# A change to a kernel

A Trainium2 kernel in raw Bass. Each change is traced through the code before it is run; then its result is given, and at the end why.

## The inputs

From the reference program:

~~~python
kernel_name = 'mk_adj_preln_d1_adj_r2_99bdff'
_drawn_inputs = setup_inputs
def setup_inputs(seed: int=0):
    np.random.seed(seed)
    _w = jnp.asarray
    def _rec_inputs():
        import jax
        import jax.numpy as jnp
        _gk = jax.random.key(seed)
        x = 7.22e-05 + 1 * jax.random.normal(jax.random.fold_in(_gk, 1), (16, 512, 512), jnp.float32)
        _a = jax.random.bernoulli(jax.random.fold_in(_gk, 2), 0.00390625, (16, 512, 512))
        _a = jnp.logical_or(_a, jnp.swapaxes(_a, -1, -2))
        _a = jnp.logical_or(_a, jnp.eye(512, dtype=bool))
        adj = _a.astype(jnp.int32)
        return (x, adj)
    x, adj = _rec_inputs()
    def _L0_gnn_setup():
        import jax, jax.numpy as jnp
        import numpy as np
        import math
        D_MODEL = 512
        N_HEADS = 16
        D_HEAD = D_MODEL // N_HEADS
        B, S = (4, 1024)
        key = jax.random.key(seed)
        ks = jax.random.split(key, 10)
        x = jax.random.normal(ks[0], (B, S, D_MODEL), dtype=jnp.float32)
        mask = jax.random.randint(ks[1], (B, S, S), 0, 2, dtype=jnp.int32)
        eye = jnp.eye(S, dtype=jnp.int32)[None]
        mask = jnp.maximum(mask, eye)
        std = 1.0 / math.sqrt(D_MODEL)
        Wq = jax.random.normal(ks[2], (D_MODEL, D_MODEL), dtype=jnp.float32) * std
        Wk = jax.random.normal(ks[3], (D_MODEL, D_MODEL), dtype=jnp.float32) * std
        Wv = jax.random.normal(ks[4], (D_MODEL, D_MODEL), dtype=jnp.float32) * std
        Wo = jax.random.normal(ks[5], (D_MODEL, D_MODEL), dtype=jnp.float32) * std
        bq = jnp.zeros((D_MODEL,), dtype=jnp.float32)
        bk = jnp.zeros((D_MODEL,), dtype=jnp.float32)
        bv = jnp.zeros((D_MODEL,), dtype=jnp.float32)
        bo = jnp.zeros((D_MODEL,), dtype=jnp.float32)
        return {'x': x, 'mask': mask, 'Wq': Wq, 'bq': bq, 'Wk': Wk, 'bk': bk, 'Wv': Wv, 'bv': bv, 'Wo': Wo, 'bo': bo}
    _L0_gnn_all = _L0_gnn_setup()
    _L0_gnn_in = {k: v for k, v in _L0_gnn_all.items() if k in ('Wq', 'bq', 'Wk', 'bk', 'Wv', 'bv', 'Wo', 'bo')}
    del _L0_gnn_all
    return {'x': x, 'adj': adj, 'L0_gnn_Wq': _L0_gnn_in['Wq'], 'L0_gnn_bq': _L0_gnn_in['bq'], 'L0_gnn_Wk': _L0_gnn_in['Wk'], 'L0_gnn_bk': _L0_gnn_in['bk'], 'L0_gnn_Wv': _L0_gnn_in['Wv'], 'L0_gnn_bv': _L0_gnn_in['bv'], 'L0_gnn_Wo': _L0_gnn_in['Wo'], 'L0_gnn_bo': _L0_gnn_in['bo']}
def setup_inputs(seed=0):
    import zlib
    import numpy as np
    out = dict(_drawn_inputs(seed))
    spreads = {'L0_gnn_bq': (0.0, 0.645),
     'L0_gnn_bk': (0.0, 0.8),
     'L0_gnn_bv': (0.0, 0.1),
     'L0_gnn_bo': (0.0, 0.1)}
    factors = {}
    for name, (base, spread) in spreads.items():
        noise = np.random.default_rng([zlib.crc32(name.encode()), seed]).standard_normal(out[name].shape)
        drawn = base * np.exp(spread * noise) if base else spread * noise
        out[name] = jnp.asarray(drawn.astype(out[name].dtype))
    for name, factor in factors.items():
        out[name] = (out[name] * factor).astype(out[name].dtype)
    return out
~~~

## The kernel

This version passes the check below. Parts that the changes do not touch are left out, as marked.

~~~python
from contextlib import ExitStack
import concourse.bass as bass
from concourse import mybir
ALU = mybir.AluOpType
ACT = mybir.ActivationFunctionType
F32 = mybir.dt.float32
F32R = mybir.dt.float32r
BF16 = mybir.dt.bfloat16
I32 = mybir.dt.int32
P = 128
HEADS = 16
GROUP = 4
NT = 4
SLOTS = 64
# ... lines 15 to 21 stand in the diff
P_RING = 8
VECTOR_MASKED = (1, 3, 5, 7)
# ... lines 24 to 30 stand in the diff
RING = []
# ... lines 32 to 37 stand in the diff
def attention_block(nc, x, adj, Wq, bq, Wk, bk, Wv, bv, Wo, bo, out):
    B, S, D = x.shape
    DH = D // HEADS
    SCALE = float(DH) ** -0.5
    assert S == NT * P and D == NT * P and DH * GROUP == P
    x_rows = x.rearrange("b (t p) d -> (b t) p d", p=P)
    adj_rows = adj.rearrange("b (t p) d -> (b t) p d", p=P)
    out_rows = out.rearrange("b (t p) d -> (b t) p d", p=P)
    with ExitStack() as ctx:
        def sb(name, shape, dt):
            return ctx.enter_context(nc.sbuf_tensor(name, shape, dt))
        def sem(name):
            return ctx.enter_context(nc.semaphore(name))
        w_hi = {n: sb(f"w{n}_hi", [P, NT, D], F32R) for n in "qkvo"}
        w_lo = {n: sb(f"w{n}_lo", [P, NT, D], F32R) for n in "qkvo"}
        hT_hi = sb("hT_hi", [P, NT, S], F32R)
        hT_lo = sb("hT_lo", [P, NT, S], F32R)
        q_stack = sb("q_stack", [STACK + 2, NT, GROUP, S], F32R)
        k_stack = sb("k_stack", [STACK + 2, NT, GROUP, S], F32R)
        v_sb = sb("v_sb", [P, 2, NT, D], F32)
        oT_hi = sb("oT_hi", [P, NT, S], F32R)
        oT_lo = sb("oT_lo", [P, NT, S], F32R)
        x_tile = sb("x_tile", [P, 2, D], F32)
        adj_tile = sb("adj_tile", [P, S], I32)
        bias_q = sb("bias_q", [P, NT, S], BF16)
        bias_k = sb("bias_k", [P, NT, S], BF16)
        probs = sb("probs", [P, P_RING, S], F32)
        part_hi = sb("part_hi", [P, 2, S], F32R)
        part_lo = sb("part_lo", [P, 2, S], F32R)
        y_tile = sb("y_tile", [P, 2, D], F32)
        cols = sb("cols", [P, 3 * NT + 1], F32)
        bq_col, bk_col, bv_col = (cols[:, NT * i:NT * i + NT] for i in range(3))
        minus_half = cols[:, 3 * NT:3 * NT + 1]
        bo_row = sb("bo_row", [P, D], F32)
        ident = sb("ident", [P, P], F32)
        ident_b = ident[:].bitcast(BF16).rearrange("p (q two) -> p q two", two=2)[:, :, 1]
        stats = sb("stats", [P, 6], F32)
        mean_var = sb("mean_var", [P, 2, 2], F32)
# ... lines 76 to 79 left out
        c_parts = sb("c_parts", [P, 2, 16], F32R)
        c_rows = sb("c_rows", [32, P], F32R)
        ps1 = ctx.enter_context(nc.psum_tensor("ps1", [P, 3, S], F32))
# ... lines 83 to 91 stand in the diff
        y_in = [sem("y_in0"), sem("y_in1")]
        y_out = [sem("y_out0"), sem("y_out1")]
        stack_in = {"q": sem("q_stack_in"), "k": sem("k_stack_in")}
        c_in = sem("c_in")
        stats_done, aggr_done = sem("stats_done"), sem("aggr_done")
        var_done, rstd_done, norm_done = sem("var_done"), sem("rstd_done"), sem("norm_done")
        h_turned, h_hi_done, h_lo_done = sem("h_turned"), sem("h_hi_done"), sem("h_lo_done")
        bias_done = sem("bias_done")
        m_turned, m_done = sem("m_turned"), sem("m_done")
        qkv_done, out_done = sem("qkv_done"), sem("out_done")
        qk_hi_done, qk_lo_done = sem("qk_hi_done"), sem("qk_lo_done")
        v_done = sem("v_done")
        scores1, masked_max, exp1_done = sem("scores1"), sem("masked_max"), sem("exp1_done")
        ln_done, c_sum_done, c_hi_done, c_lo_done = sem("ln_done"), sem("c_sum_done"), sem("c_hi_done"), sem("c_lo_done")
        c_turned, c_rows_done = sem("c_turned"), sem("c_rows_done")
        scores2, exp2_done = sem("scores2"), sem("exp2_done")
# ... lines 108 to 113 stand in the diff
            return max(count, 0)
        def pass1(k, u):
            return (k, u - S1_AT) if u >= S1_AT else (k - 1, u + SLOTS - S1_AT)
        def bank1(item):
            return ps1[:, RING.index(item) % 3, :]
        def pass2(k, u):
            return (k, u - S2_AT) if u >= S2_AT else (k - 1, u + SLOTS - S2_AT)
# ... lines 121 to 127 stand in the diff
        @block.sync
        def _(sp):
# ... lines 130 to 138 stand in the diff
                    sp.wait_ge(bias_done, due(4 * b + t))
                    sp.dma_start(adj_tile[:], adj_rows[bass.ds(row, 1)].rearrange("a p d -> (a p) d")
                                 ).then_inc(adj_in, 16)
# ... lines 142 to 155 stand in the diff
                    return
                kind, g = QK_ORDER[i]
                stack = q_stack if kind == "q" else k_stack
                lo_row = 64 if kind == "q" else 32
                sp.wait_ge(scores2, due(64 * (b - 1) + 16 * (g + 1)))
                sp.wait_ge(qk_hi_done, due(8 * b + i + 1))
                hi_rows = [r for r in (0, 32, 64) if r != lo_row]
                for j in range(GROUP):
                    sp.dma_start(stack[hi_rows[0]:hi_rows[0] + 32, g, j, :].bitcast(F32),
                                 part_hi[32 * j:32 * j + 32, i % 2, :].bitcast(F32)).then_inc(stack_in[kind], 16)
                sp.wait_ge(qk_lo_done, due(8 * b + i + 1))
                for j in range(GROUP):
                    sp.dma_start(stack[lo_row:lo_row + 32, g, j, :].bitcast(F32),
                                 part_lo[32 * j:32 * j + 32, i % 2, :].bitcast(F32)).then_inc(stack_in[kind], 16)
                for j in range(GROUP):
# ... lines 171 to 204 stand in the diff
        @block.gpsimd
        def _(pool):
            nc.gpsimd.memset(ident[:], 0.0).then_inc(ident_done, 1)
            nc.gpsimd.memset(minus_half, -0.5).then_inc(ident_done, 1)
            pool.wait_ge(ident_done, 2)
            nc.gpsimd.affine_select(out=ident[:], in_=ident[:], compare_op=ALU.not_equal, fill=1.0, base=0,
                                    pattern=[[-1, P]], channel_multiplier=1).then_inc(ident_done, 1)
            def form_rstd(b, t):
                if have(b):
                    pool.wait_ge(aggr_done, due(4 * b + t + 1))
                    nc.gpsimd.tensor_scalar(mean_var[:, t % 2, 1:2], mean_var[:, t % 2, 1:2], LN_EPS, None, ALU.add
                                            ).then_inc(var_done, 1)
                    pool.wait_ge(var_done, due(4 * b + t + 1))
                    nc.gpsimd.tensor_tensor(rstd[:, t % 2, :], mean_var[:, t % 2, 1:2], minus_half, ALU.pow
# ... lines 219 to 239 stand in the diff
                kind, n = QK_ORDER[i]
                if have(k):
                    act.wait_ge(stack_in[kind], due(192 * (4 * k + n + 1)))
            def load_c(b, g):
                if have(b):
                    act.wait_ge(c_rows_done, due(4 * b + g + 1))
                    for part in range(2):
                        act.dma_start(q_stack[STACK + part:STACK + part + 1, g, :, :].rearrange("a j (t q) -> a (j t) q", q=P).bitcast(F32),
# ... lines 248 to 265 stand in the diff
                        col = 4 * j + qt
                        act.wait_ge(masked_max, due(64 * b + n + 1))
                        if n % 16 == 0:
                            act.wait_ge(ln_done, due(4 * b + g))
                        item = bank1(("s", (u - 1) % SLOTS))
                        nc.scalar.activation(item, item, ACT.Exp, scale=-1.0,
                                             bias=neg_max[:, g % 2, col:col + 1],
                                             accum_out=exp_sum[:, col:col + 1]).then_inc(exp1_done, 1)
                        if n % 16 == 15:
                            act.wait_ge(exp1_done, due(64 * b + n + 1))
                            act.wait_ge(c_lo_done, due(4 * b + g))
                            nc.scalar.activation(c_all[:], exp_sum[:], ACT.Ln).then_inc(ln_done, 1)
                    if u in O_HI_AT and have(k - 1):
                        g = O_HI_AT[u]
                        act.wait_ge(pv_done, due(16 * (k - 1) + 4 * g + 4))
                        if g == 0:
# ... lines 282 to 292 stand in the diff
                    b, n = pass2(k, u)
                    if have(b):
                        if n % 4 == 0:
                            act.wait_ge(pv_done, due(16 * b + n // 4 - 1))
                        act.wait_ge(scores2, due(64 * b + n + 1))
                        nc.scalar.activation(probs[:, n % P_RING, :], ps2[:, n % 2, :], ACT.Exp, scale=SCALE
# ... lines 299 to 302 left out
                    for kind, n, rel in TURNS.get(u, ()):
                        if kind == "h" and have(k):
                            act.wait_ge(h_turned, due(4 * k + n + 1))
                            if n == 0:
# ... lines 307 to 332 stand in the diff
                    dve.wait_ge(m_turned, due(2 * b))
                    dve.wait_ge(masked_max, due(64 * (b - 1) + 48 + 4 * t + 4))
                    dve.wait_ge(adj_in, due(16 * (4 * b + t + 1)))
                    nc.vector.tensor_scalar(bias_q[:, t, :], adj_tile[:], 0.0, MASKED, ALU.is_equal, ALU.mult
                                            ).then_inc(bias_done, 1)
            def form_c(b, g):
                dve.wait_ge(ln_done, due(4 * b + g + 1))
                nc.vector.tensor_tensor(c_all[:], neg_max[:, g % 2, :], c_all[:], ALU.subtract).then_inc(c_sum_done, 1)
# ... lines 341 to 344 left out
                nc.vector.scalar_tensor_tensor(out=c_parts[:, 1, :], in0=c_all[:], scalar=1.0 / SCALE,
                                               in1=c_parts[:, 0, :].bitcast(F32), op0=ALU.mult, op1=ALU.subtract
                                               ).then_inc(c_lo_done, 1)
            def take_turn(k, kind, n, rel):
                b = k + rel
                if not have(b):
                    return
                if kind == "h":
                    dve.wait_ge(h_hi_done, due(4 * b + n + 1))
                    nc.vector.scalar_tensor_tensor(
                        out=hT_lo[:, :, P * n:P * n + P], in0=bank1((kind, n, rel)).rearrange("p (t q) -> p t q", q=P), scalar=0.0,
                        in1=hT_hi[:, :, P * n:P * n + P].bitcast(F32), op0=ALU.max, op1=ALU.subtract
                    ).then_inc(h_lo_done, 1)
                elif kind == "m":
# ... lines 359 to 362 left out
                                          ).then_inc(m_done, 1)
                else:
                    dve.wait_ge(c_turned, due(4 * b + n + 1))
# ... lines 366 to 382 stand in the diff
                    b, n = pass1(k, u)
                    if have(b):
                        g, qt, j = n // 16, n % 16 // 4, n % 4
# ... lines 386 to 389 left out
                        nc.vector.tensor_tensor_reduce(bank1(("s", u)), bank1(("s", u)), bias_q[:, qt, :], -SCALE, 3.0e38,
                                                       ALU.add, ALU.min, neg_max[:, g % 2, col:col + 1]
                                                       ).then_inc(masked_max, 1)
                    b, n = pass2(k, u - 1) if u else pass2(k - 1, SLOTS - 1)
                    if have(b) and n % 8 in VECTOR_MASKED:
                        dve.wait_ge(exp2_done, due(64 * b + n + 1))
                        nc.vector.scalar_tensor_tensor(out=probs[:, n % P_RING, :], in0=bias_k[:, n % 16 // 4, :], scalar=-MASKED,
                                                       in1=probs[:, n % P_RING, :], op0=ALU.add, op1=ALU.min
                                                       ).then_inc(probs_masked, 1)
                    if u in C_AT:
                        g, rel = C_AT[u]
                        if have(k + rel):
# ... lines 402 to 405 left out
                    if u in O_LO_AT and have(k - 1):
                        g = O_LO_AT[u]
                        dve.wait_ge(o_hi_done, due(4 * (k - 1) + g + 1))
                        nc.vector.scalar_tensor_tensor(out=oT_lo[:, g, :], in0=psO[:], scalar=bv_col[:, g:g + 1],
# ... lines 410 to 428 stand in the diff
                            wait_stack_loaded(*((b, i - 2) if i >= 2 else (b - 1, i + 6)))
                            nc.vector.scalar_tensor_tensor(out=part_lo[:, i % 2, :], in0=psP[:, T % 2, :], scalar=bias,
# ... lines 431 to 459 stand in the diff
                for kb, i in before:
                    if i % 3 != at % 3:
                        continue
                    if RING[i][0] == "s":
                        b, n = pass1(kb, RING[i][1])
                        if have(b):
                            pe.wait_ge(exp1_done, due(64 * b + n + 1))
                            return
                        continue
                    kind, n, rel = RING[i]
                    b = kb + rel
                    if not have(b):
                        continue
                    if kind == "h":
                        pe.wait_ge(h_hi_done, due(4 * b + n + 1))
                        pe.wait_ge(h_lo_done, due(4 * b + n + 1))
                    elif kind == "m":
# ... lines 477 to 480 left out
            def three_products(acc, w_h, w_l, m_h, m_l, kt):
                nc.tensor.matmul(acc, w_h, m_h, start=(kt == 0), stop=False)
                nc.tensor.matmul(acc, w_h, m_l, start=False, stop=False)
# ... lines 484 to 505 stand in the diff
                    last = three_products(acc, w_hi[kind][:, kt, rows], w_lo[kind][:, kt, rows],
                                          hT_hi[:, kt, :], hT_lo[:, kt, :], kt)
                elif kind == "v":
                    last = three_products(acc, hT_hi[:, kt, rows], hT_lo[:, kt, rows],
                                          w_hi["v"][:, kt, :], w_lo["v"][:, kt, :], kt)
                else:
                    last = three_products(acc, oT_hi[:, kt, rows], oT_lo[:, kt, rows],
                                          w_hi["o"][:, kt, :], w_lo["o"][:, kt, :], kt)
                if kt == NT - 1:
                    last.then_inc(out_done if kind == "o" else qkv_done, 1)
            def turn(k, kind, n, rel):
                b = k + rel
                if not have(b):
                    return
                bank = bank1((kind, n, rel))
                wait_bank1(k, (kind, n, rel))
# ... lines 522 to 528 stand in the diff
                    for i in range(2 * NT):
                        key_tile, t = 2 * n + i // NT, i % NT
                        last = nc.tensor.transpose(bank[:, 64 * i:64 * i + 64].bitcast(BF16),
                                                   bias_q[:, t, P * key_tile:P * key_tile + P], ident_b)
                    last.then_inc(m_turned, 1)
                else:
# ... lines 535 to 542 stand in the diff
                    b, n = pass1(k, u)
                    if have(b):
                        g, qt, j = n // 16, n % 16 // 4, n % 4
                        if n % 16 == 0:
                            pe.wait_ge(stack_in["q"], due(192 * (4 * b + g + 1)))
                            pe.wait_ge(stack_in["k"], due(192 * (4 * b + g + 1)))
                        wait_bank1(k, ("s", u))
                        nc.tensor.matmul(bank1(("s", u)), q_stack[0:STACK, g, j, P * qt:P * qt + P],
                                         k_stack[0:STACK, g, j, :], start=True, stop=True).then_inc(scores1, 1)
                    b, n = pass2(k, u)
                    if have(b):
# ... lines 554 to 559 stand in the diff
                        last = nc.tensor.matmul(ps2[:, n % 2, :], k_stack[:, g, j, P * kt:P * kt + P], q_stack[:, g, j, :],
                                                start=True, stop=(n % 8 in VECTOR_MASKED))
                        if n % 8 not in VECTOR_MASKED:
                            last = nc.tensor.matmul(ps2[:, n % 2, :], ident_b[:], bias_k[:, kt, :], start=False, stop=True)
                        last.then_inc(scores2, 1)
                    project(k, u)
                    if u % 4 == 2 and have(k - 1):
                        b, n = k - 1, u // 4
                        g, kt = n // 4, n % 4
                        if kt == 0:
                            pe.wait_ge(o_hi_done, due(4 * b + g))
                            pe.wait_ge(o_lo_done, due(4 * b + g))
                        if g == 0:
                            pe.wait_ge(v_done, due(4 * b + kt + 1))
                        pe.wait_ge(exp2_done, due(64 * b + 4 * n + 4))
                        pe.wait_ge(probs_masked, due(MASKED_ALL * b + masked_before(4 * n + 4)))
                        for j in range(GROUP):
                            at = DH * (GROUP * g + j)
                            last = nc.tensor.matmul(psO[32 * j:32 * j + 32, :], v_sb[:, 1 - parity, kt, at:at + DH],
                                                    probs[:, (4 * n + j) % P_RING, :], start=(kt == 0), stop=(kt == NT - 1))
                        last.then_inc(pv_done, 1)
                    for kind, n, rel in TURNS.get(u, ()):
# ... lines 582 to 588 stand in the diff
    import concourse.bacc as _bacc
    from concourse import mybir as _mybir
# ... lines 591 to 601 left out
~~~

## The check

Each version is built for the chip and then run in the instruction-level simulator with its race detector on. The run must end, and the outputs must be finite and agree with the reference within bounds. A version can fail by a data race, a semaphore race, a deadlock, NaN or inf, wrong values, a read of memory that it has not written, or a refusal by the build. The simulator fills memory that was never written with NaN and refuses most reads of bytes that still belong to an earlier tile.

## Change 1, to the kernel above

~~~diff
--- before.py
+++ after.py
@@ -15,7 +15,6 @@
 S1_AT, S2_AT = 35, 60
 ADJ_AT = (17, 24, 30, 36)
 BIAS_AT = (24, 30, 36, 46)
-SPLIT_AT = (2, 8, 19, 25)
 MASKED = -2.0 ** 100
 LN_EPS = 1e-5
 STACK = 96
@@ -24,7 +23,10 @@
 TILES = ([("o", t) for t in range(4)]
          + [("q", 0), ("k", 0), ("v", 0), ("q", 1), ("k", 1), ("v", 1), ("q", 2), ("k", 2),
             ("v", 2), ("v", 3), ("q", 3), ("k", 3)])
+FIRST_TILES = [None, ("v", 0), ("v", 1), ("v", 2), ("q", 0), ("k", 0), ("v", 3), ("q", 1), ("k", 1), None, ("q", 2),
+               ("k", 2), None, None, ("q", 3), ("k", 3)]
 QKV_TILES = [x for x in TILES if x[0] != "o"]
+FIRST_QKV_TILES = [x for x in FIRST_TILES if x]
 QK_ORDER = [x for x in TILES if x[0] in "qk"]
 TURNS = {1: [("h", 0, 0)], 5: [("h", 1, 0)], 8: [("c", 1, -1)], 10: [("h", 2, 0)], 13: [("h", 3, 0)],
          24: [("c", 2, -1)], 40: [("c", 3, -1)], 53: [("m", 0, 0)], 56: [("c", 0, 0)], 61: [("m", 1, 0)]}
@@ -32,6 +34,7 @@
 for _u in range(SLOTS):
     _c = [x for x in TURNS.get(_u, ()) if x[0] == "c"]
     RING += _c + [("s", _u)] + [x for x in TURNS.get(_u, ()) if x not in _c]
+LAST_OUT_AT = {36: 0, 42: 1, 52: 2}
 O_HI_AT = {16: 0, 31: 1, 47: 2, 63: 3}
 O_LO_AT = {17: 0, 32: 1, 48: 2, 63: 3}
 C_AT = {4: (1, -1), 20: (2, -1), 36: (3, -1), 52: (0, 0)}
@@ -83,9 +86,14 @@
         ps2 = ctx.enter_context(nc.psum_tensor("ps2", [P, 2, S], F32))
         psP = ctx.enter_context(nc.psum_tensor("psP", [P, 2, S], F32))
         psO = ctx.enter_context(nc.psum_tensor("psO", [P, S], F32))
-        w_in = {n: sem(f"w{n}_in") for n in "qkvo"}
-        small_in = sem("small_in")
-        w_hi_done, w_lo_done = sem("w_hi_done"), sem("w_lo_done")
+        w_in = {n: sem(f"w{n}_in") for n in "qko"}
+        wv_in = [sem(f"wv_in{t}") for t in range(NT)]
+        cols_in, cols_turned, cols_done = sem("cols_in"), sem("cols_turned"), sem("cols_done")
+        bo_in, ones_done = sem("bo_in"), sem("ones_done")
+        w_hi_done = {n: sem(f"w{n}_hi_done") for n in "qkvo"}
+        w_lo_done = {n: sem(f"w{n}_lo_done") for n in "qkvo"}
+        first_x_in = [sem("first_x_in2"), sem("first_x_in3")]
+        last_y_in = [sem("last_y_in2"), sem("last_y_in3")]
         ident_done = sem("ident_done")
         x_in = [sem("x_in0"), sem("x_in1")]
         adj_in = sem("adj_in")
@@ -108,6 +116,26 @@
         probs_masked = sem("probs_masked")
         pv_done, o_hi_done, o_lo_done = sem("pv_done"), sem("o_hi_done"), sem("o_lo_done")
         y_plus_bo, y_done = sem("y_plus_bo"), sem("y_done")
+        w_staged = {"q": probs[:, 0:4, :], "k": probs[:, 4:8, :], "v": v_sb[:, 1, :, :], "o": probs[:, 0:4, :]}
+        LAST = B - 1
+        last_turn_bank = RING.index(("c", 3, -1)) % 3
+        last_out = [psP[:, 0, :], psP[:, 1, :]] + [ps1[:, i, :] for i in range(3) if i != last_turn_bank]
+        def x_view(b, t):
+            return (y_tile if b == 0 and t >= 2 else x_tile)[:, t % 2, :]
+        def x_landed(b, t):
+            if b == 0:
+                return (first_x_in[t - 2] if t >= 2 else x_in[t]), 16
+            return x_in[t % 2], 16 * (2 * b + t // 2)
+        def y_view(b, t):
+            return (x_tile if b == LAST and t >= 2 else y_tile)[:, t % 2, :]
+        def tile_at(k, T):
+            if k == 0:
+                return FIRST_TILES[T] and FIRST_TILES[T] + (0,)
+            kind, n = TILES[T]
+            b = k - 2 if kind == "o" else k
+            return (kind, n, b) if have(b) and (kind != "o" or b != LAST) else None
+        def qkv_before(b, kind, n):
+            return 12 * b + (QKV_TILES if b else FIRST_QKV_TILES).index((kind, n))
         def have(b):
             return 0 <= b < B
         def due(count):
@@ -121,7 +149,7 @@
         def masked_before(n):
             return n // 8 * len(VECTOR_MASKED) + sum(i < n % 8 for i in VECTOR_MASKED)
         MASKED_ALL = masked_before(SLOTS)
-        def blocks(step, first=-1):
+        def blocks(step, first):
             for k in range(first, B + 2):
                 step(k, k % 2)
         block = ctx.enter_context(nc.Block())
@@ -130,9 +158,9 @@
             def load_x(b, t):
                 if have(b):
                     row = 4 * b + t
-                    sp.wait_ge(h_turned, due(4 * b + t - 1))
-                    sp.dma_start(x_tile[:, t % 2, :], x_rows[bass.ds(row, 1)].rearrange("a p d -> (a p) d")
-                                 ).then_inc(x_in[t % 2], 16)
+                    sp.wait_ge(h_turned, due(4 * b + t - 1) if b else 0)
+                    sp.dma_start(x_view(b, t), x_rows[bass.ds(row, 1)].rearrange("a p d -> (a p) d")
+                                 ).then_inc(x_landed(b, t)[0], 16)
             def load_adj(b, t):
                 if have(b):
                     row = 4 * b + t
@@ -142,14 +170,19 @@
             def load_y(b, t):
                 if have(b):
                     row = 4 * b + t
-                    sp.wait_ge(y_out[t % 2], due(16 * (2 * b + t // 2)))
-                    sp.dma_start(y_tile[:, t % 2, :], x_rows[bass.ds(row, 1)].rearrange("a p d -> (a p) d")
-                                 ).then_inc(y_in[t % 2], 16)
+                    if b == LAST and t >= 2:
+                        sp.wait_ge(h_turned, 4 * B)
+                    else:
+                        sp.wait_ge(y_out[t % 2], due(16 * (2 * b + t // 2)))
+                    if b == 0 and t < 2:
+                        sp.wait_ge(h_turned, 4)
+                    sp.dma_start(y_view(b, t), x_rows[bass.ds(row, 1)].rearrange("a p d -> (a p) d")
+                                 ).then_inc(last_y_in[t - 2] if b == LAST and t >= 2 else y_in[t % 2], 16)
             def store_y(b, t):
                 if have(b):
                     row = 4 * b + t
                     sp.wait_ge(y_done, due(4 * b + t + 1))
-                    sp.dma_start(out_rows[bass.ds(row, 1)].rearrange("a p d -> (a p) d"), y_tile[:, t % 2, :]
+                    sp.dma_start(out_rows[bass.ds(row, 1)].rearrange("a p d -> (a p) d"), y_view(b, t)
                                  ).then_inc(y_out[t % 2], 16)
             def load_stack(b, i):
                 if not have(b):
@@ -171,34 +204,36 @@
                     sp.dma_start(stack[hi_rows[1]:hi_rows[1] + 32, g, j, :].bitcast(F32),
                                  part_hi[32 * j:32 * j + 32, i % 2, :].bitcast(F32)).then_inc(stack_in[kind], 16)
             def load_weight(n, w):
-                at = 4 * ("qkvo".index(n) % 2)
-                if n in "vo":
-                    sp.wait_ge(w_lo_done, "qkvo".index(n) - 1)
-                sp.dma_start(probs[:, at:at + 4, :], w.rearrange("(t p) d -> p t d", p=P)).then_inc(w_in[n], 16)
+                if n == "o":
+                    sp.wait_ge(w_lo_done["q"], 1)
+                sp.dma_start(w_staged[n], w.rearrange("(t p) d -> p t d", p=P)).then_inc(w_in[n], 16)
             def step(k, parity):
                 for u in range(SLOTS):
-                    if u == 1: load_x(k, 2)
-                    if u == 5: load_x(k, 3)
-                    if k == 0 and u == 2: load_weight("v", Wv)
-                    if k == 0 and u == 6: load_weight("o", Wo)
+                    if u == 1 and k > 0: load_x(k, 2)
+                    if u == 5 and k > 0: load_x(k, 3)
                     if u == 12: load_x(k + 1, 0)
                     if u == 15: load_x(k + 1, 1)
                     if u in ADJ_AT: load_adj(k, ADJ_AT.index(u))
                     if u < 20 and u % 4 == 1 and u >= 5: store_y(k - 2, (u - 5) // 4)
-                    if u in (7, 11): load_y(k - 2, (u + 1) // 4)
+                    if u in (7, 11) and k - 2 != LAST: load_y(k - 2, (u + 1) // 4)
                     if u in (44, 46): load_y(k - 1, (u - 44) // 2)
+                    if u in (48, 50) and k - 1 == LAST: load_y(LAST, (u - 44) // 2)
                     if u % 4 == 1:
-                        T, b = (u // 4 - 1, k) if u >= 4 else (15, k - 1)
-                        if TILES[T][0] in "qk":
-                            load_stack(b, QK_ORDER.index(TILES[T]))
-            step(-1, 1)
+                        done = tile_at(k, u // 4 - 1) if u >= 4 else tile_at(k - 1, 15)
+                        if done and done[0] in "qk":
+                            load_stack(done[2], QK_ORDER.index(done[:2]))
+            load_x(0, 0)
+            load_x(0, 1)
+            for t in range(NT):
+                sp.dma_start(w_staged["v"][:, t, :], Wv.rearrange("(t p) d -> p t d", p=P)[:, t, :]).then_inc(wv_in[t], 16)
+            load_x(0, 2)
+            load_x(0, 3)
+            for i, vector in enumerate((bq, bk, bv)):
+                sp.dma_start(c_rows[NT * i:NT * i + NT, :].bitcast(F32), vector.rearrange("(t p) -> t p", p=P)).then_inc(cols_in, 16)
             load_weight("q", Wq)
             load_weight("k", Wk)
-            with nc.allow_non_contiguous_dma(reason="three bias vectors, once"):
-                sp.dma_start(bq_col, bq.rearrange("(t p) -> p t", p=P)).then_inc(small_in, 16)
-                sp.dma_start(bk_col, bk.rearrange("(t p) -> p t", p=P)).then_inc(small_in, 16)
-                sp.dma_start(bv_col, bv.rearrange("(t p) -> p t", p=P)).then_inc(small_in, 16)
-            sp.dma_start(bo_row[:], bo.rearrange("(a d) -> a d", a=1).to_broadcast([P, D])).then_inc(small_in, 16)
+            sp.dma_start(bo_row[:], bo.rearrange("(a d) -> a d", a=1).to_broadcast([P, D])).then_inc(bo_in, 16)
+            load_weight("o", Wo)
             blocks(step, first=0)
             for s in y_out:
                 sp.wait_ge(s, 16 * 2 * B)
@@ -219,21 +254,29 @@
                                             ).then_inc(rstd_done, 1)
             def add_bo(b, t):
                 if have(b):
-                    pool.wait_ge(y_in[t % 2], due(16 * (2 * b + t // 2 + 1)))
-                    nc.gpsimd.tensor_tensor(y_tile[:, t % 2, :], y_tile[:, t % 2, :], bo_row[:], ALU.add
+                    if b == LAST and t >= 2:
+                        pool.wait_ge(last_y_in[t - 2], 16)
+                    else:
+                        pool.wait_ge(y_in[t % 2], due(16 * (2 * b + t // 2 + 1)))
+                    nc.gpsimd.tensor_tensor(y_view(b, t), y_view(b, t), bo_row[:], ALU.add
                                             ).then_inc(y_plus_bo, 1)
             def step(k, parity):
-                form_rstd(k, 2)
-                add_bo(k - 2, 2)
-                form_rstd(k, 3)
-                add_bo(k - 2, 3)
+                if k > 0:
+                    form_rstd(k, 2)
+                    if k - 2 != LAST:
+                        add_bo(k - 2, 2)
+                    form_rstd(k, 3)
+                    if k - 2 != LAST:
+                        add_bo(k - 2, 3)
                 for t in range(2):
                     form_rstd(k + 1, t)
-                if k == 0:
-                    pool.wait_ge(small_in, 64)
-                for t in range(2):
+                for t in range(NT if k - 1 == LAST else 2):
                     add_bo(k - 1, t)
-            blocks(step)
+            for t in range(NT):
+                form_rstd(0, t)
+            nc.gpsimd.memset(k_stack[STACK:STACK + 2].bitcast(F32), 1.0).then_inc(ones_done, 1)
+            pool.wait_ge(bo_in, 16)
+            blocks(step, first=0)
         @block.scalar
         def _(act):
             def wait_stack_loaded(k, i):
@@ -248,18 +291,28 @@
                                       c_rows[16 * part:16 * part + 16, :].bitcast(F32)).then_inc(c_in, 16)
             nc.scalar.preload_act_table_set("natural_log_exp_and_others")
             def split_weight(n):
-                w = "qkvo"[n]
-                act.wait_ge(w_in[w], 16)
-                nc.scalar.activation(w_hi[w][:], probs[:, 4 * (n % 2):4 * (n % 2) + 4, :], ACT.Identity).then_inc(w_hi_done, 1)
+                act.wait_ge(w_in[n], 16)
+                nc.scalar.activation(w_hi[n][:], w_staged[n], ACT.Identity).then_inc(w_hi_done[n], 1)
+            def split_wv(t):
+                act.wait_ge(wv_in[t], 16)
+                nc.scalar.activation(w_hi["v"][:, t, :], w_staged["v"][:, t, :], ACT.Identity).then_inc(w_hi_done["v"], 1)
             def step(k, parity):
                 for u in range(SLOTS):
                     if k == 0:
-                        if u in SPLIT_AT:
-                            split_weight(SPLIT_AT.index(u))
+                        if u in (0, 2):
+                            split_wv(u)
+                            split_wv(u + 1)
+                        if u == 3:
+                            act.wait_ge(cols_turned, 1)
+                            nc.scalar.activation(cols[:, 0:3 * NT], ps2[:, 0, 0:3 * NT], ACT.Identity).then_inc(cols_done, 1)
+                        if u == 9: split_weight("q")
+                        if u == 14: split_weight("k")
                         if u == 16:
-                            act.wait_ge(small_in, 64)
+                            act.wait_ge(cols_done, 1)
+                        if u == 25: split_weight("o")
                         if u == 59:
-                            act.wait_ge(w_lo_done, 4)
+                            act.wait_ge(w_lo_done["k"], 1)
+                            act.wait_ge(w_lo_done["o"], 1)
                     b, n = pass1(k, u - 1) if u else pass1(k - 1, SLOTS - 1)
                     if have(b):
                         g, qt, j = n // 16, n % 16 // 4, n % 4
@@ -282,11 +335,12 @@
                             act.wait_ge(out_done, due(4 * (k - 1)))
                         nc.scalar.activation(oT_hi[:, g, :], psO[:], ACT.Identity, bias=bv_col[:, g:g + 1]).then_inc(o_hi_done, 1)
                     if u % 4 == 0:
-                        T, b = (u // 4 - 1, k) if u else (15, k - 1)
-                        kind, n = TILES[T]
-                        if kind in "qk" and have(b):
+                        T = (u // 4 - 1) % 16
+                        done = tile_at(k if u else k - 1, T)
+                        if done and done[0] in "qk":
+                            kind, n, b = done
                             i = QK_ORDER.index((kind, n))
-                            act.wait_ge(qkv_done, due(12 * b + QKV_TILES.index((kind, n)) + 1))
+                            act.wait_ge(qkv_done, due(qkv_before(b, kind, n) + 1))
                             wait_stack_loaded(*((b, i - 2) if i >= 2 else (b - 1, i + 6)))
                             bias = (bq_col if kind == "q" else bk_col)[:, n:n + 1]
                             nc.scalar.activation(part_hi[:, i % 2, :], psP[:, T % 2, :], ACT.Identity, bias=bias).then_inc(qk_hi_done, 1)
@@ -307,26 +361,25 @@
                                 act.wait_ge(qkv_done, due(12 * k))
                             nc.scalar.activation(hT_hi[:, :, P * n:P * n + P], bank1((kind, n, rel)).rearrange("p (t q) -> p t q", q=P),
                                                  ACT.Relu).then_inc(h_hi_done, 1)
-            blocks(step)
+            blocks(step, first=0)
         @block.vector
         def _(dve):
-            nc.vector.memset(k_stack[STACK:STACK + 2].bitcast(F32), 1.0)
             def wait_stack_loaded(k, i):
                 kind, n = QK_ORDER[i]
                 if have(k):
                     dve.wait_ge(stack_in[kind], due(192 * (4 * k + n + 1)))
             def ln_stats(b, t):
                 if have(b):
-                    dve.wait_ge(x_in[t % 2], due(16 * (2 * b + t // 2 + 1)))
+                    dve.wait_ge(*x_landed(b, t))
                     dve.wait_ge(aggr_done, due(4 * b + t))
-                    nc.vector.bn_stats(stats[:], x_tile[:, t % 2, :]).then_inc(stats_done, 1)
+                    nc.vector.bn_stats(stats[:], x_view(b, t)).then_inc(stats_done, 1)
                     dve.wait_ge(norm_done, due(4 * b + t - 1))
                     dve.wait_ge(stats_done, due(4 * b + t + 1))
                     nc.vector.bn_aggr(mean_var[:, t % 2, :], stats[:]).then_inc(aggr_done, 1)
             def normalise(b, t):
                 if have(b):
                     dve.wait_ge(rstd_done, due(4 * b + t + 1))
-                    nc.vector.tensor_scalar(x_tile[:, t % 2, :], x_tile[:, t % 2, :], mean_var[:, t % 2, 0:1],
+                    nc.vector.tensor_scalar(x_view(b, t), x_view(b, t), mean_var[:, t % 2, 0:1],
                                             rstd[:, t % 2, :], ALU.subtract, ALU.mult).then_inc(norm_done, 1)
             def form_bias(b, t):
                 if have(b):
@@ -366,17 +419,29 @@
                     dve.wait_ge(c_in, due(32 * (4 * b + n)))
                     nc.vector.tensor_copy(c_rows[:], bank1((kind, n, rel))[0:32, 0:P]).then_inc(c_rows_done, 1)
             def split_weight(n):
-                w = "qkvo"[n]
-                dve.wait_ge(w_hi_done, n + 1)
-                nc.vector.tensor_tensor(w_lo[w][:], probs[:, 4 * (n % 2):4 * (n % 2) + 4, :], w_hi[w][:].bitcast(F32),
-                                        ALU.subtract).then_inc(w_lo_done, 1)
+                dve.wait_ge(w_hi_done[n], 1)
+                nc.vector.tensor_tensor(w_lo[n][:], w_staged[n], w_hi[n][:].bitcast(F32), ALU.subtract).then_inc(w_lo_done[n], 1)
+            def split_wv(t):
+                dve.wait_ge(w_hi_done["v"], t + 1)
+                nc.vector.tensor_tensor(w_lo["v"][:, t, :], w_staged["v"][:, t, :], w_hi["v"][:, t, :].bitcast(F32), ALU.subtract
+                                        ).then_inc(w_lo_done["v"], 1)
             def step(k, parity):
                 for u in range(SLOTS):
                     if k == 0:
-                        if u in SPLIT_AT:
-                            split_weight(SPLIT_AT.index(u))
+                        if u in (1, 3):
+                            split_wv(u - 1)
+                            split_wv(u)
+                        if u == 3:
+                            ln_stats(0, 2)
+                            ln_stats(0, 3)
+                        if u == 7:
+                            normalise(0, 2)
+                            normalise(0, 3)
+                        if u == 12: split_weight("q")
+                        if u == 15: split_weight("k")
+                        if u == 26: split_weight("o")
                         if u == 16:
-                            dve.wait_ge(small_in, 64)
+                            dve.wait_ge(cols_done, 1)
                     for kind, n, rel in TURNS.get(u, ()):
                         if kind == "c":
                             take_turn(k, kind, n, rel)
@@ -410,19 +475,21 @@
                                                        in1=oT_hi[:, g, :].bitcast(F32), op0=ALU.add, op1=ALU.subtract
                                                 ).then_inc(o_lo_done, 1)
                     if u % 4 == 1:
-                        T, kb = (u // 4 - 1, k) if u >= 4 else (15, k - 1)
-                        kind, n = TILES[T]
-                        b = kb - 2 if kind == "o" else kb
-                        if have(b) and kind == "o":
+                        T = (u // 4 - 1) % 16
+                        done = tile_at(k if u >= 4 else k - 1, T)
+                        if k - 2 == LAST and T < NT:
+                            done = ("o", T, LAST)
+                        kind, n, b = done or (None, None, None)
+                        if kind == "o":
                             dve.wait_ge(out_done, due(4 * b + n + 1))
                             dve.wait_ge(y_plus_bo, due(4 * b + n + 1))
-                            nc.vector.tensor_tensor(y_tile[:, n % 2, :], psP[:, T % 2, :], y_tile[:, n % 2, :], ALU.add
+                            nc.vector.tensor_tensor(y_view(b, n), last_out[n] if b == LAST else psP[:, T % 2, :], y_view(b, n), ALU.add
                                                     ).then_inc(y_done, 1)
-                        elif have(b) and kind == "v":
-                            dve.wait_ge(qkv_done, due(12 * b + QKV_TILES.index((kind, n)) + 1))
+                        elif kind == "v":
+                            dve.wait_ge(qkv_done, due(qkv_before(b, kind, n) + 1))
                             dve.wait_ge(pv_done, due(16 * (b - 1)))
                             nc.vector.tensor_copy(v_sb[:, parity, n, :], psP[:, T % 2, :]).then_inc(v_done, 1)
-                        elif have(b):
+                        elif kind in ("q", "k"):
                             i = QK_ORDER.index((kind, n))
                             dve.wait_ge(qk_hi_done, due(8 * b + i + 1))
                             bias = (bq_col if kind == "q" else bk_col)[:, n:n + 1]
@@ -431,29 +498,36 @@
                                                            in1=part_hi[:, i % 2, :].bitcast(F32), op0=ALU.add, op1=ALU.subtract
                                                            ).then_inc(qk_lo_done, 1)
                     if u in BIAS_AT: form_bias(k, BIAS_AT.index(u))
-                    if u == 4: ln_stats(k, 2)
-                    if u == 7: normalise(k, 2)
-                    if u == 9: ln_stats(k, 3)
-                    if u == 12: normalise(k, 3)
+                    if k > 0:
+                        if u == 4: ln_stats(k, 2)
+                        if u == 7: normalise(k, 2)
+                        if u == 9: ln_stats(k, 3)
+                        if u == 12: normalise(k, 3)
                     if u == 40: ln_stats(k + 1, 0)
                     if u == 42: ln_stats(k + 1, 1)
                     if u == 46: normalise(k + 1, 0)
                     if u == 50: normalise(k + 1, 1)
-            blocks(step)
+            ln_stats(0, 0)
+            ln_stats(0, 1)
+            normalise(0, 0)
+            normalise(0, 1)
+            blocks(step, first=0)
         @block.tensor
         def _(pe):
             def wait_tile_out(k, T):
-                kind, n = TILES[T]
-                if not have(k - 2 if kind == "o" else k):
-                    return
+                while tile_at(k, T) is None:
+                    k, T = (k, T - 2) if T >= 2 else (k - 1, T + 14)
+                    if k < 0:
+                        return
+                kind, n, b = tile_at(k, T)
                 if kind == "o":
-                    pe.wait_ge(y_done, due(4 * (k - 2) + n + 1))
+                    pe.wait_ge(y_done, due(4 * b + n + 1))
                 elif kind == "v":
-                    pe.wait_ge(v_done, due(4 * k + n + 1))
+                    pe.wait_ge(v_done, due(4 * b + n + 1))
                 else:
                     i = QK_ORDER.index((kind, n))
-                    pe.wait_ge(qk_hi_done, due(8 * k + i + 1))
-                    pe.wait_ge(qk_lo_done, due(8 * k + i + 1))
+                    pe.wait_ge(qk_hi_done, due(8 * b + i + 1))
+                    pe.wait_ge(qk_lo_done, due(8 * b + i + 1))
             def wait_bank1(k, item):
                 at = RING.index(item)
                 before = [(k, i) for i in reversed(range(at))] + [(k - 1, i) for i in reversed(range(at, len(RING)))]
@@ -484,22 +558,21 @@
                 return nc.tensor.matmul(acc, w_l, m_h, start=False, stop=(kt == NT - 1))
             def project(k, u):
                 T, kt = u // 4, u % 4
-                kind, n = TILES[T]
-                b = k - 2 if kind == "o" else k
-                if not have(b):
+                if tile_at(k, T) is None:
                     return
+                kind, n, b = tile_at(k, T)
                 if kt == 0:
                     wait_tile_out(*((k, T - 2) if T >= 2 else (k - 1, T + 14)))
                     if T == 0:
                         pe.wait_ge(o_hi_done, due(4 * b + 4))
                         pe.wait_ge(o_lo_done, due(4 * b + 4))
-                    if T == 4:
-                        pe.wait_ge(h_hi_done, due(4 * b + 4))
-                        pe.wait_ge(h_lo_done, due(4 * b + 4))
-                    if k == 0 and n == 0:
-                        pe.wait_ge(w_lo_done, "qkv".index(kind) + 1)
-                    if k == 1 and T == 4:
-                        pe.wait_ge(w_lo_done, 4)
+                    if T == 4 or k == 0 and kind == "v":
+                        pe.wait_ge(h_hi_done, due(4 * b + (4 if T == 4 else n + 1)))
+                        pe.wait_ge(h_lo_done, due(4 * b + (4 if T == 4 else n + 1)))
+                    if k == 0 and n == 0 and kind in "qk" or b == 0 and T == 0:
+                        pe.wait_ge(w_lo_done[kind], 1)
+                if k == 0 and n == 0 and kind == "v":
+                    pe.wait_ge(w_lo_done["v"], kt + 1)
                 acc = psP[:, T % 2, :]
                 rows = slice(P * n, P * n + P)
                 if kind in "qk":
@@ -522,7 +595,7 @@
                 if kind == "h":
                     pe.wait_ge(norm_done, due(4 * b + n + 1))
                     for t in range(NT):
-                        last = nc.tensor.transpose(bank[:, P * t:P * t + P], x_tile[:, n % 2, P * t:P * t + P], ident[:])
+                        last = nc.tensor.transpose(bank[:, P * t:P * t + P], x_view(b, n)[:, P * t:P * t + P], ident[:])
                     last.then_inc(h_turned, 1)
                 elif kind == "m":
                     pe.wait_ge(bias_done, due(4 * b + 4))
@@ -535,8 +608,27 @@
                     pe.wait_ge(c_lo_done, due(4 * b + n + 1))
                     nc.tensor.transpose(bank[0:32, 0:P], c_parts[:].rearrange("p a n -> p (a n)").bitcast(F32), ident[:]
                                         ).then_inc(c_turned, 1)
+            def project_last(g):
+                pe.wait_ge(o_hi_done, 4 * LAST + g + 1)
+                pe.wait_ge(o_lo_done, 4 * LAST + g + 1)
+                if g == 0:
+                    pe.wait_ge(y_done, 4 * LAST)
+                    pe.wait_ge(exp1_done, 64 * B)
+                for n in range(NT):
+                    rows = slice(P * n, P * n + P)
+                    last = three_products(last_out[n], oT_hi[:, g, rows], oT_lo[:, g, rows], w_hi["o"][:, g, :], w_lo["o"][:, g, :], g)
+                    if g == NT - 1:
+                        last.then_inc(out_done, 1)
             def step(k, parity):
                 for u in range(SLOTS):
+                    if k == B and u in LAST_OUT_AT:
+                        project_last(LAST_OUT_AT[u])
+                    if k == B + 1 and u == 0:
+                        project_last(NT - 1)
+                    if k == 0 and u == 2:
+                        pe.wait_ge(cols_in, 48)
+                        nc.tensor.transpose(ps2[:, 0, 0:3 * NT], c_rows[0:3 * NT, :].bitcast(F32), ident[0:3 * NT, 0:3 * NT]
+                                            ).then_inc(cols_turned, 1)
                     for kind, n, rel in TURNS.get(u, ()):
                         if kind == "c":
                             turn(k, kind, n, rel)
@@ -554,6 +646,9 @@
                         g, kt, j = n // 16, n % 16 // 4, n % 4
                         if n % 16 == 0:
                             pe.wait_ge(c_in, due(32 * (4 * b + g + 1)))
+                        if b == 0 and n == 0:
+                            pe.wait_ge(ones_done, 1)
+                            pe.wait_ge(cols_done, 1)
                         if g == 0 and j == 0:
                             pe.wait_ge(m_done, due(2 * b + kt // 2 + 1))
                         pe.wait_ge(exp2_done, due(64 * b + n - 1))
@@ -582,7 +677,7 @@
                         if kind != "c":
                             turn(k, kind, n, rel)
             pe.wait_ge(ident_done, 3)
-            blocks(step)
+            blocks(step, first=0)
 _INS = ['x', 'adj', 'L0_gnn_Wq', 'L0_gnn_bq', 'L0_gnn_Wk', 'L0_gnn_bk', 'L0_gnn_Wv', 'L0_gnn_bv', 'L0_gnn_Wo', 'L0_gnn_bo']
 def kernel(**inputs):
     import numpy as _np
~~~

### Trace

1. Hunks in order.
- `SPLIT_AT` goes; `FIRST_TILES`, `FIRST_QKV_TILES` and `LAST_OUT_AT` come in.
- Semaphores: `wv_in[t]`, `cols_in/turned/done`, `bo_in`, `ones_done`, per-weight `w_hi_done/w_lo_done`, `first_x_in`, `last_y_in`.
- Helpers: `w_staged` (q, o in `probs[0:4]`, k in `probs[4:8]`, v in `v_sb[:,1]`), `last_out` (two `psP` banks, two `ps1` banks), `x_view`, `y_view`, `x_landed`, `tile_at`, `qkv_before`.
- SP: loads through the views; prologue loads; biases go into `c_rows[0:12]`.
- Pool: rstd prologue, the ones memset moves here, `add_bo` reordered for LAST.
- ACT, DVE: new split slots, `cols` copied from `ps2[:,0]`, block -1 removed.
- PE: `wait_tile_out` skips None tiles, `project_last`, bias transpose, new waits.

2. `x_in` counts. Batch 0 raises `x_in[0]`, `x_in[1]` once each (16). Batch 1: t=0 waits 16·2=32, its second increment; t=2 waits 16·3=48. Batch 15, t=3: 16·31, which is 1+2·15 loads. The counts agree. `load_x(1,0)` waits `h_turned>=3`, later than the turn of (0,0) that read the slot.

3. Batch 0 tiles 2, 3 in `y_tile`. `load_y(0,0/1)` waits `h_turned>=4`, which follows the PE's transposes and, through `norm_done`, the DVE's writes. Closed by that wait.

4. `mean_var`/`rstd` slot reuse with the new order stats 0,1, norm 0,1, stats 2,3, norm 2,3. `ln_stats(0,2)` waits `norm_done>=1`, `(0,3)` waits `>=2`; both normalises precede on the DVE. `form_rstd(0,2)` rewrites `rstd[:,0]` after `aggr_done>=3`, which follows `norm_done>=1`. `stats` reuse is held by `aggr_done`. Ordered.

5. Deadlock at k=0? DVE u=1 waits `w_hi_done["v"]` from ACT u=0, which needs only `wv_in`. ACT u=1 waits `h_turned>=1`; PE needs `norm_done>=1` (prologue). ACT u=3 waits `cols_turned` from PE u=2, with no projection before u=4. PE u=4..7 waits h 1 and `w_lo_done["v"]` 1..4 (DVE u=1, 3). PE u=5 turns h1 after `project`. PE u=8 (v1) waits h 2: ACT u=5, DVE u=6. DVE u=7 normalises 2, 3; PE turns them at u=10, 13. DVE u=9 copies v0 (`qkv_done>=1`, PE u=7). PE u=12 (v2) waits h 3 (DVE u=11) and `v_done>=1`. DVE u=12 waits ACT u=9; DVE u=13 copies v1, then h3. PE u=16 (q0) waits `v_done>=2`, h 4, `w_lo_done["q"]`. No cycle so far.

6. SP blocks on `w_lo_done["q"]` before its steps. That split (DVE u=12) depends on no SP step load: first `adj` is needed at DVE u=24, stacks later. It completes.

7. Count order. `FIRST_QKV_TILES` has 12 entries, so `12*b` holds. Its q/k order q0,k0,q1,k1,q2,k2,q3,k3 equals `QK_ORDER`; v runs 0..3. `part_hi` parity `i % 2` is unchanged. `psP` reuse: T=11 looks at 9 (None), then 7 (q1); T=14 reaches 10; T=15 reaches 11. Block 1, T=4: T=2, 0 are None (b=-1), then (0,14). T=1 at k=0 falls to k=-1 and returns. v3 at T=6 waits h 4.

8. ACT timing at k=0: q0 evacuated at u=20, k0 at u=24, both after `cols_done` at u=16. `load_stack` follows at u=21, 25; pass 1 begins at u=35. k3 loads at (1,u=1) as before.

9. Staging reuse. Wo into `probs[0:4]` waits `w_lo_done["q"]`, which follows ACT's read through `w_hi_done["q"]`. First exp2 into `probs` is at u=60, after the u=59 waits on k and o. `v_sb[:,1]` is next written by the v0 copy of batch 1, after `qkv_done>=15`, which follows PE's wait on `w_lo_done["v"]>=4`. First `o` tile (k=2, T=0, b=0) waits `w_lo_done["o"]`.

10. `c_rows` as bias staging. PE reads rows 0:12 after `cols_in>=48`, the full count of three DMAs. The first DVE write of `c_rows` (u=56) waits `c_turned>=1`, incremented by a later PE transpose; the Trainium skill, "PSUM — Partial Sum Buffer", states that matmuls complete in program order. The transpose takes a [12,128] input with a 12×12 identity to [128,12]; `cols[p, 4i+t]` = vector[128t+p], matching the old layout. ACT reads `ps2[:,0]` after `cols_turned`; PE's next write of that bank waits `cols_done`. The DMA uses `.bitcast(F32)` on both ends' dtype, so no cast.

11. Ones rows. Pool memsets partitions 96:98 of `k_stack`, a quadrant start in SBUF. Pass 1 reads `0:STACK` only; pass 2 waits `ones_done`. Pool neighbours touch other tensors. `bo_row` is read after `bo_in>=16`.

12. `last_out` banks. RING order up to u=40: extras h1, h5, c8, h10, h13, c24 precede, so ("c",3,-1) has index 40+6=46, bank 1. `last_out[2:4]` are banks 0 and 2. In block B, `ps1` use: pass 1 of LAST until u=34, c turns at u=8 (index 10, bank 1), u=24 (index 29, bank 2), u=40 (bank 1). Is the DVE read of bank 2 after the u=24 turn ordered before u=36? ("s",26) has index 32, bank 2; `wait_bank1` meets index 29 first; its "c" branch is among the lines left out. Independently, pass 2 at u=28 (n=32, g=2) waits `c_in>=32·(4b+3)`, which follows `c_rows_done`. Exp reads are covered by `exp1_done>=64B`.

13. Does the c turn at u=40 wait wrongly? Its predecessor on bank 1 within block B: ("s",37) has no batch and is skipped; ("s",34), index 40, bank 1, gives `exp1_done>=64B`, reached at ACT u=35. No later `RING` item has a batch.

14. `psP` for LAST. Block B tiles T=0..3 (o of batch 14) are read before `y_done>=4·LAST`=60. The earlier k3/q3 readers were waited at T=0, 1. Each group has its own bank, `start` at g=0, `stop` at g=3.

15. `project_last` waits. g=0 at u=36 needs o_hi/lo 61 (u=16, 17); g=1 at u=42 needs 62 (u=31, 32); g=2 at u=52 needs 63 (u=47, 48, after `pv_done` 16·15+12 from PE u=46); g=3 needs u=63. `oT` overwrite at g=0 waits `out_done>=60`, PE u=15 of block B. `out_done` then rises 61..64, and DVE block B+1 u=5..17 waits 61..64; at u=1, T=15 is None.

16. `y` for LAST. `y_in` counts up to batch 14 are unchanged; (15,0) waits 16·31 and its load waits `y_out[0]>=480`, the store of (14,2) at u=13. Tiles 2, 3 land in `x_tile` after `h_turned>=64`. Pool block B: add_bo (14,2),(14,3), then (15,0..3), so `y_plus_bo` counts in order to 64. Final `y_out` is 32 stores each, 512. Stores (15,0) and (15,2) share `y_out[0]` in flight, but only the total is waited.

17. PSUM bank pairs in block B+1: DVE reads `last_out[n]` after its group's last matmul while PE writes other banks.

18. Weighing. No cycle, count mismatch or unordered access was found in the printed lines. The riskiest new accesses are the matmuls into `ps1` banks 0 and 2, closed by `pe.wait_ge(exp1_done, 64 * B)` and the `c_in` wait, and the bias transpose out of the F32R tensor `c_rows`, closed by `cols_in>=48`. The forecast is a pass.

Verdict before the run: it passes the check (chance of passing: 77 in 100).

### Result

The version failed with a data race.

~~~text
RaceCondition: Serialization hazard (Pool instruction with Q7 core 6 writing SBUF partitions 96-111 then Pool instruction with Q7 core 0 writing SBUF partitions 96-111): the earlier instruction is Pool instruction #16 and engine Pool is only synchronized with Pool instructions through #15 when the current instruction issues; two Q7 cores both reading, or both writing, the same 16 SBUF partitions at the same time can corrupt data and hang the Pool engine (seen on trn2 hardware). Make the Pool engine wait for the earlier instruction's completion before it issues the current one.
Earlier instruction:
I-2523 :  PL TensorTensor wait:S[var_done]>=4 out=[dt.float32@rstd_set+1:[[2, 128], [1, 1]]] in=[dt.float32@mean_var_set+3:[[4, 128], [1, 1]], dt.float32@cols_set+12:[[13, 128], [1, 1]]] op=AluOpType.pow  update:S[rstd_done]++1
Current instruction:
I-2524 :  PL Memset out=[dt.float32@k_stack_set+786432:[[8192, 2], [1, 8192]]] mode=Const constant=1065353216  update:S[ones_done]++1
~~~

## Trying a fix

The message pairs Pool instruction #16, the `ALU.pow` of `form_rstd(0, 3)` that raises `rstd_done`, with the next one, the memset of `k_stack[STACK:STACK + 2]`. Cores are counted from the operand's start partition: for the 128-partition pow, core 6 writes partitions 96-111; for the memset, which starts at 96, core 0 writes there. The pow's own `var_done` wait covers only #15. Different tensors do not help. Moving the memset from the DVE to Pool brought this in. The reverse pair is also open: the following `form_rstd(1, 0)` waits for `aggr_done`, not for the memset. A repair can supply a completion wait on both sides: `rstd_done` 4 before the memset and `ones_done` 1 after it. The other printed Pool compute operands start at partition 0.

~~~diff
--- before.py
+++ after.py
@@ -275,5 +275,7 @@
             for t in range(NT):
                 form_rstd(0, t)
+            pool.wait_ge(rstd_done, 4)
             nc.gpsimd.memset(k_stack[STACK:STACK + 2].bitcast(F32), 1.0).then_inc(ones_done, 1)
+            pool.wait_ge(ones_done, 1)
             pool.wait_ge(bo_in, 16)
             blocks(step, first=0)
~~~

The prologue issues four pows, so `rstd_done` reaches 4 exactly when the last one ends; its fifth increment comes from Pool after the wait. `ones_done` rises once, and the memset needs no other engine, so neither wait can deadlock. Every later Pool instruction then finds the memset complete. No data or count changes. The remaining risk is a second fault hidden behind this first one, in the reused banks or the last-batch output path; the printed waits there appear sound. Chance of passing: 82 in 100.

The patched version passed the check.

The pass confirms that the two waits remove the reported hazard and that no further fault was hidden behind it in the check; the patched version was not run on a chip. The patch cures the fault and keeps the memset on Pool. It gives up the overlap of the memset with the `pow` before it and the add of `form_rstd(1, 0)` after it. The second wait was not tested alone, so the run does not show its need; it rests on the open pair that the printed code shows.

## Why change 1 failed

The deciding rule comes from the message: two Q7 cores may not both read, or both write, the same 16 partitions at once, whatever the tensors. The Trainium skill, "GPSIMD Engine Reference", says that consecutive Pool instructions are no barrier between cores, but its example is a stale read. Before the change VectorE ran the memset, and every printed Pool compute operand started at partition 0, so each core kept to its own partitions. The message reports corruption and hangs on trn2.

The trace in hindsight. Step 11 visited the instruction and closed it with "Pool neighbours touch other tensors." It assumed that Pool instructions on disjoint bytes need no ordering, and it took "a quadrant start in SBUF" as the only question that the partition range raises. The printed code showed the exposure: `STACK = 96` makes this the only printed Pool compute instruction that does not start at partition 0, and no `pool.wait_ge` stands between it and the `pow`, while the `affine_select` and the `pow` each wait on an earlier Pool instruction. The skill's warning about Q7 cores was reason to ask which core serves partitions 96:98.

Step 18's conclusion that no unordered access stands in the printed lines, and its forecast of a pass, are therefore false. Step 10 is loose: in the bias DMA `.bitcast(F32)` stands only on the destination, and the source is already fp32. The counts of steps 2 and 7 and the `RING` indices of step 12 hold. The trace named no second fault, and the patched version passed without showing one.

To carry over. When a change lets two Pool compute instructions whose operands start at different partitions be in flight together, count the Q7 cores from each start partition. Where different cores would both read, or both write, the same 16 partitions, check that a completion wait separates the two instructions, even when they touch different tensors.
